# A change to a kernel

A Trainium2 kernel in Tile for eight cores. Each change is traced through the code before it is run; then its result is given, and at the end why.

## The inputs

From the reference program:

~~~python
kernel_name = 'mk_adj_preln_d4_adj_128_52b722'
~~~

The reference program's inputs, by name, type and shape, before any split over the cores:

~~~text
x: bfloat16 [3327, 128]
adj: bfloat16 [3327, 3327]
L0_gnn_Wq: bfloat16 [1024, 128]
L0_gnn_Wk: bfloat16 [1024, 128]
L0_gnn_Wv: bfloat16 [1024, 128]
L0_gnn_Wo: bfloat16 [128, 1024]
L1_gnn_embed: bfloat16 [128, 128]
L1_gnn_layer: bfloat16 [256, 128]
L1_gnn_embed_bias: bfloat16 [128]
L1_gnn_layer_bias: bfloat16 [128]
L2_gnn_weight: bfloat16 [128, 128]
L2_gnn_bias: bfloat16 [128]
L3_gnn_W_in: bfloat16 [128, 128]
L3_gnn_W_out: bfloat16 [128, 128]
~~~

## The kernel

This version passes the check below. Parts that the changes do not touch are left out, as marked.

~~~python
import math
import concourse.bass as bass
from concourse import mybir
from concourse.masks import make_identity
BF = mybir.dt.bfloat16
FP = mybir.dt.float32
A = mybir.AluOpType
F = mybir.ActivationFunctionType
AX = mybir.AxisListType
N = 3327
NB = 416
MT = 26
RL = 448
HS = 17
BLK = [(512 * i, 512) for i in range(6)] + [(3072, 256)]
GT = RL * 128 + 3328
SCALE = 128 ** -0.5
def input_shard_spec():
    return {}
def kernel(tc, ins, outs):
    nc = tc.nc
    x, adj, out = ins["x"], ins["adj"], outs[0]
    pid = nc.partition_id()
    def pool(name, bufs, **kw):
        cm = tc.tile_pool(name=name, bufs=bufs, **kw)
        return cm, cm.__enter__()
    dram_cm, dram = pool("dram", 1, space=bass.MemoryType.DRAM)
    const_cm, const = pool("const", 1)
    psS_cm, psS = pool("psS", 2, space=bass.MemoryType.PSUM)
    psA_cm, psA = pool("psA", 1, space=bass.MemoryType.PSUM)
    accs = [psA.tile([128, 512], FP, name=f"acc{i}") for i in range(2)]
    par = [0]
    qpl, kpl = (dram.tile([8, GT], BF, name=n) for n in ("qpl", "kpl"))
    vfl = dram.tile([GT * 8], BF, name="vfl")
    opl = dram.tile([9, 53376], FP, name="opl")
    edr = [dram.tile([8, 128, MT * w // 8], BF, name=f"edr{b}") for b, (_, w) in enumerate(BLK)]
    def S3(dt=FP):
        if dt == FP:
            return psS.tile([128, 3, 512], FP, name="S")
        return psS.tile([128, 3, 1024], BF, name="S")
    def aux(dt=FP):
        t = accs[1 - par[0]]
        return t[:] if dt == FP else t[:].bitcast(BF)
# ... lines 44 to 48 left out
    ident = const.tile([128, 128], BF, name="ident")
    WoT = const.tile([128, 8, 128], BF, name="WoT")
    xo = const.tile([104, 4, 128], BF, name="xo")
    x1 = const.tile([104, 4, 128], FP, name="x1")
    mhalf = const.tile([128, 4], FP, name="mhalf")
    att_cm, att = pool("att", 1)
    V_sb = att.tile([128, HS, MT, 9], BF, name="V_sb")
    kq_cm, kq = pool("kq", 2)
    eb_cm, ebp = pool("eb", 2)
    pb_cm, pb = pool("pb", 3)
    ob_cm, obp = pool("ob", 2)
    esh_cm, esp = pool("eshare", 1)
    an52, mine = {}, {}
    def eprep_load(b, eng=nc.sync):
        n0, w = BLK[b]
        r = w // 8
        an = esp.tile([64, 3328], BF, name="an52")
        nc.vector.memset(an[:r, 3327:3328], -30000.0)
        r0 = pid * r + n0
        if b < len(BLK) - 1:
            eng.dma_start(out=an[:r, :N], in_=adj[bass.ds(r0, r), :])
        else:
            eng.dma_start(out=an[:r - 1, :N], in_=adj[bass.ds(r0, r - 1), :])
            eng.dma_start(out=an[r - 1:r, :N], in_=adj[bass.ds(nc.s_assert_within(r0 + r - 1 - is7, 0, N - 1), 1), :])
        an52[b] = an
    def eprep_half(b, k):
        r = BLK[b][1] // 8
        st = {}
        def tr(i0, i1):
            if i0 == 0:
                st["ps"] = aux(BF)
                if k == 0:
                    mine[b] = esp.tile([128, MT, r], BF, name="mine")
            av = an52[b][:].rearrange("n (p t) -> n t p", t=MT)
            for i in range(i0, i1):
                nc.tensor.transpose(st["ps"][:, r * i:r * i + r], av[:r, 13 * k + i, :], ident[:r, :r])
        def ex():
            nc.scalar.activation(mine[b][:, 13 * k:13 * k + 13, :].rearrange("p t n -> p (t n)"), st["ps"][:, :13 * r], F.Exp, scale=2.0)
        return [lambda i=i: tr(i, min(i + 2, 13)) for i in range(0, 13, 2)] + [ex]
    def bcast(parts):
        with tc.collective(replica_groups=[list(range(8))], shared_outs=[p[0] for p in parts], sems=len(parts)) as cc:
            for p, recv in zip(parts, cc.sems):
                inc = cc.remote_dma_broadcast_einops(p[1], p[2], remote_sem=recv, repeat=p[3])
                cc.wait_inc(recv, inc if isinstance(inc, int) else 16, acquire=[p[0]])
    def flat(m):
        return m.rearrange("p t n -> p (t n)")
    def eprep_send(b):
        bcast([(edr[b][:], edr[b][:], flat(mine[b][:]), "R p f -> S R p f")])
    def new_E(b):
        r = BLK[b][1] // 8
        return ebp.tile([128, 8 * MT * 64], BF, name="E")[:, :8 * MT * r].rearrange("p (r t n) -> p r t n", r=8, t=MT)
    def load_E(b):
        E = new_E(b)
        nc.sync.dma_start(out=E.rearrange("p r t n -> p r (t n)"), in_=edr[b][:, :, :].rearrange("r p f -> p r f"))
        return E
    def load_heads(s):
        K = kq.tile([128, 3328], BF, name="K")
        Q = kq.tile([128, 3328], BF, name="Q")
        nc.vector.memset(K[:, 3327:3328], 0.0)
        nc.vector.memset(Q[:, 3327:3328], 0.0)
        Vr = kq.tile([128, 4, MT * 8], BF, name="Vr")
        nc.vector.memset(Vr[96:128, :, 200:208], 0.0)
        o = off0 + 3327 * 4 * s
        for g in range(4):
            nc.sync.dma_start(out=K[32 * g:32 * g + 8, :N], in_=kpl[:, bass.ds(o + 3327 * g, N)])
            nc.sync.dma_start(out=Q[32 * g:32 * g + 8, :N], in_=qpl[:, bass.ds(o + 3327 * g, N)])
        vv = vfl[bass.ds(o * 8, 4 * N * 8)].rearrange("(g f) -> g f", g=4)
        nc.sync.dma_start(out=Vr[:127, :, :], in_=vv[:, :127 * 208].rearrange("g (p f) -> p g f", p=127))
        nc.sync.dma_start(out=Vr[127:128, :, :200], in_=vv[None, :, 127 * 208:])
        nc.vector.tensor_copy(V_sb[:, 4 * s:4 * s + 4, :, 0:8], Vr[:].rearrange("p g (t e) -> p g t e", e=8))
        return K, Q
    with tc.tile_pool(name="pro", bufs=1) as pro, tc.tile_pool(name="pro2", bufs=3) as pro2, tc.tile_pool(name="pro3", bufs=6) as pro3:
        xr = pro.tile([112, 4, 128], BF, name="xr")
# ... lines 122 to 124 left out
        for wname in ("L0_gnn_Wk", "L0_gnn_Wq", "L0_gnn_Wv"):
            wn[wname] = pro2.tile([128, 8, 128], BF, name="wn")
# ... lines 127 to 129 left out
        z = pro.tile([128, 208], BF, name="z")
# ... lines 131 to 135 left out
        ps = S3(BF)
        for wi, wname in enumerate(("L0_gnn_Wk", "L0_gnn_Wq", "L0_gnn_Wv")):
            wt = pro.tile([128, 1024], BF, name=wname + "T")
# ... lines 139 to 145 left out
        hT = pro.tile([128, 4, 112], BF, name="hT")
        ps = aux(BF)
# ... lines 148 to 150 left out
        par[0] = 1
        for fn in eprep_half(0, 0):
            fn()
        E = new_E(0)
        m0 = mine[0]
        def store_nat(wi, a, nat):
            if wi < 2:
                dst = (kpl, qpl)[wi]
                nc.sync.dma_start(out=dst[:, 112 * a * 128:112 * (a + 1) * 128].rearrange("h (r w) -> r h w", w=128), in_=nat[:].rearrange("p (h w) -> p h w", h=8))
            else:
                nc.sync.dma_start(out=vfl[112 * a * 1024:112 * (a + 1) * 1024].rearrange("(r f) -> r f", f=1024), in_=nat[:])
        WN = ("L0_gnn_Wk", "L0_gnn_Wq", "L0_gnn_Wv")
        def project(a):
            for wi, wname in enumerate(WN):
                ps = S3()
                for hf in range(2):
                    nc.tensor.matmul(ps[:112, hf, :], hT[:, a, :], wT[wname][:, 512 * hf:512 * hf + 512], start=True, stop=True)
                nat = pro3.tile([112, 1024], BF, name="nat")
                if (3 * a + wi) % 2:
                    nc.vector.tensor_copy(nat[:].rearrange("p (b f) -> p b f", b=2), ps[:112, 0:2, :])
                else:
                    nc.scalar.copy(nat[:].rearrange("p (b f) -> p b f", b=2), ps[:112, 0:2, :])
                store_nat(wi, a, nat)
        project(0)
        project(1)
        par[0] = 0
        for fn in eprep_half(0, 1):
            fn()
        bcast([(E[:, :, 0:13, :], E[:, :, 0:13, :].rearrange("p r t n -> p r (t n)"), flat(m0[:, 0:13, :]), "R p f -> S p R f"),
               (E[:, :, 13:26, :], E[:, :, 13:26, :].rearrange("p r t n -> p r (t n)"), flat(m0[:, 13:26, :]), "R p f -> S p R f")])
        nc.gpsimd.memset(V_sb[:, :, :, 8:9], 1.0)
        KQ = load_heads(0)
        natq = {}
        def project_steps(a):
            steps = []
            for wi, wname in enumerate(WN):
                for hf in range(2):
                    def mm(wi=wi, wname=wname, hf=hf):
                        p = aux()
                        if hf == 0:
                            natq[wi] = pro3.tile([112, 1024], BF, name="nat")
                        nc.tensor.matmul(p[:112, :], hT[:, a, :], wT[wname][:, 512 * hf:512 * hf + 512], start=True, stop=True)
                        nc.vector.tensor_copy(natq[wi][:, 512 * hf:512 * hf + 512], p[:112, :])
                        if hf == 1:
                            store_nat(wi, a, natq[wi])
                    steps.append([mm, lambda: None])
            return steps
        def zero_tails():
            for dst in (qpl, kpl):
                nc.sync.dma_start(out=dst[:, RL * 128:].rearrange("h (p f) -> p h f", p=16), in_=z[:16, None, :].broadcast_to([16, 8, 208]))
            nc.sync.dma_start(out=vfl[RL * 1024:].rearrange("(p f) -> p f", p=128), in_=z[:])
        queue = []
        step_state = {"cur": [], "E": None, "KQ": None}
        def run_fill(left):
            cur = step_state["cur"]
            if not cur and queue:
                batch = queue[0]
                if callable(batch):
                    queue.pop(0)
                    batch()
                    return
                if len(batch) <= left:
                    queue.pop(0)
                    cur = step_state["cur"] = list(batch)
            if cur:
                cur.pop(0)()
        def attn(s, b, KQ, E):
            n0, w = BLK[b]
            r = w // 8
            acc = accs[par[0]]
            Kv = KQ[0][:].rearrange("e (p t) -> e t p", t=MT)
            Q = KQ[1]
            tw_ = 512 // w
            units = [(tp, h) for tp in range(MT // tw_) for h in range(4)]
            G = (len(units) + 2) // 3
            for gi in range(G):
                if gi >= 1:
                    run_fill(G - 1 - gi)
                grp = units[3 * gi:3 * gi + 3]
                L = len(grp)
                S = S3()
                for k, (tp, h) in enumerate(grp):
                    for j in range(tw_):
                        nc.tensor.matmul(S[:, k, w * j:w * j + w], Kv[32 * h:32 * h + 8, tw_ * tp + j, :], Q[32 * h:32 * h + 8, n0:n0 + w], start=True, stop=True)
                Pg = pb.tile([128, 3, 512], BF, name="Pg")
                nc.scalar.activation(Pg[:, :L, :], S[:, :L, :], F.Exp, scale=SCALE)
                Pm = pb.tile([128, 3, 512], BF, name="Pm")
                a = 0
                while a < L:
                    tp = grp[a][0]
                    e = a
                    while e < L and grp[e][0] == tp:
                        e += 1
                    for j in range(tw_):
                        nc.vector.tensor_tensor(
                            Pm[:, a:e, w * j:w * j + w].rearrange("p k (r n) -> p k r n", n=r), Pg[:, a:e, w * j:w * j + w].rearrange("p k (r n) -> p k r n", n=r),
                            E[:, None, :, tw_ * tp + j, :].broadcast_to([128, e - a, 8, r]), A.mult)
                    a = e
                for j in range(tw_):
                    for k, (tp, h) in enumerate(grp):
                        t = tw_ * tp + j
                        nc.tensor.matmul(acc[32 * h:32 * h + 9, :w], V_sb[:, 4 * s + h, t, :], Pm[:, k, w * j:w * j + w], start=(t == 0), stop=(t == MT - 1), tile_position=(0, 32 * h))
            ob = obp.tile([128, 512], FP, name="ob")
            nc.vector.tensor_copy(ob[:, :w], acc[:, :w])
            nn = min(w, N - n0)
            for g in range(4):
                o = 3327 * (4 * s + g) + n0
                nc.sync.dma_start(out=opl[:, o:o + nn], in_=ob[32 * g:32 * g + 9, :nn])
            par[0] ^= 1
        nblk = len(BLK)
        E1 = {}
        def send_direct(b):
            E1[b] = new_E(b)
            d = E1[b].rearrange("p r t n -> p r (t n)")
            bcast([(E1[b], d, flat(mine[b][:]), "R p f -> S p R f")])
        def store_E(b, E):
            nc.sync.dma_start(out=edr[b][:, :, :].rearrange("r p f -> p r f"), in_=E.rearrange("p r t n -> p r (t n)"))
        for b in range(nblk):
            queue.clear()
            if b == 0:
                queue += [lambda: eprep_load(1), lambda: None] + [eprep_half(1, 0), eprep_half(1, 1), lambda: send_direct(1), lambda: eprep_load(2)]
            if b == 1:
                queue += [lambda E=Eprev: store_E(0, E), eprep_half(2, 0), eprep_half(2, 1), lambda: eprep_send(2), lambda: eprep_load(3)]
                queue += project_steps(2)
                queue += [zero_tails]
            if b >= 2:
                if b == 2:
                    queue += [lambda E=Eprev: store_E(1, E)]
                if b + 1 < nblk:
                    queue += [eprep_half(b + 1, 0), eprep_half(b + 1, 1), lambda b=b: eprep_send(b + 1)]
                if b + 2 < nblk:
                    queue += [lambda b=b: eprep_load(b + 2)]
                if b == 2:
                    queue += project_steps(3)
                if b == 4:
                    queue += [lambda: step_state.__setitem__("KQ", load_heads(1))]
            Eprev = E
            attn(0, b, KQ, E)
            for q in queue:
                assert callable(q), (b, len(queue))
                q()
            if b == 0:
                E = E1[1]
            elif b + 1 < nblk:
                E = load_E(b + 1)
            else:
                E = load_E(0)
        KQ = step_state["KQ"]
    late_cm, late = pool("late", 1, side="right", reuse_waits="tile")
    adjT = late.tile([104, 32, NB], BF, name="adjT")
    adjc = late.tile([104, 32, NB], BF, name="adjc")
    ans = {}
    def own_rows(a):
        an = late.tile([104, 3328], BF, name="an")
        nc.vector.memset(an[:, 3327:3328], 0.0)
        if a < 3:
            nc.sync.dma_start(out=an[:, :N], in_=adj[bass.ds(pid * 416 + 104 * a, 104), :])
        else:
            nc.sync.dma_start(out=an[:103, :N], in_=adj[bass.ds(pid * 416 + 312, 103), :])
            nc.sync.dma_start(out=an[103:104, :N], in_=adj[bass.ds(lastrow, 1), :])
        ans[a] = an
    def adjT_piece(a, q):
        st = {}
        def tr(i):
            if i == 0:
                st["ps"] = aux(BF)
            nc.tensor.transpose(st["ps"][:104, 104 * i:104 * i + 104], ans[a][:, (q + i) * 104:(q + i) * 104 + 104], ident[:104, :104])
            if i == 7:
                nc.vector.tensor_copy(adjT[:, q:q + 8, 104 * a:104 * a + 104], st["ps"][:104, :832].rearrange("p (q n) -> p q n", q=8))
        return [lambda i=i: tr(i) for i in range(8)]
    def load_adjc():
        nc.gpsimd.memset(adjc[:, 31, :], 0.0)
        fl = ins["adj"][:, :].flatten()
        win = fl[bass.ds(pid * 416, 3326 * N)].rearrange("(m q) -> m q", q=N)
        nc.sync.dma_start(out=adjc[:, 0:31, :], in_=win[0:3224, 0:416].rearrange("(q p) n -> p q n", p=104))
        nc.sync.dma_start(out=adjc[:102, 31, :], in_=win[3224:3326, 0:416])
        nc.sync.dma_start(out=adjc[102:103, 31, 0:415], in_=fl[bass.ds(pid * 416 + 3326 * N, 415)][None, :])
    def load_wo():
        wo = late.tile([128, 128, 8], BF, name="wo", tag="wopx")
        nc.sync.dma_start(out=wo[:], in_=ins["L0_gnn_Wo"][:, :].rearrange("o (w h) -> o w h", h=8))
        for a in range(3):
            nc.sync.dma_start(out=xo[:, a, :], in_=x[bass.ds(pid * 416 + 104 * a, 104), :])
        nc.sync.dma_start(out=xo[:103, 3, :], in_=x[bass.ds(pid * 416 + 312, 103), :])
        nc.sync.dma_start(out=xo[103:104, 3, :], in_=x[bass.ds(lastrow, 1), :])
        wobox[0] = wo
    wobox = [None]
    def wo_steps():
        st = {}
        def tr(h):
            if h == 0:
                st["ps"] = aux(BF)
            nc.tensor.transpose(st["ps"][:, h * 128:h * 128 + 128], wobox[0][:, :, h], ident[:])
            if h == 7:
                nc.vector.tensor_copy(WoT[:].rearrange("p h w -> p (h w)"), st["ps"])
        return [lambda h=h: tr(h) for h in range(8)]
    lost = {}
    def l0_read(a):
        on = late.tile([104, 9, 128], FP, name="on")
        nc.sync.dma_start(out=on[:], in_=opl[:, bass.ds(pid * 16 + 104 * a * 128, 104 * 128)].rearrange("h (p w) -> p h w", w=128))
        rden = late.tile([104, 128], FP, name="rden")
        nc.vector.reciprocal(rden[:], on[:, 8, :])
        nn = late.tile([104, 8, 128], BF, name="nn")
        nc.vector.tensor_tensor(nn[:], on[:, 0:8, :], rden[:, None, :].broadcast_to([104, 8, 128]), A.mult)
        lost[a] = nn
    def l0_steps(a):
        st = {}
        def tr(h):
            if h == 0:
                st["ps"] = aux(BF)
            nc.tensor.transpose(st["ps"][:, 104 * h:104 * h + 104], lost[a][:, h, :], ident[:104, :104])
            if h == 7:
                st["OT"] = late.tile([128, 8, 104], BF, name="OT")
                nc.vector.tensor_copy(st["OT"][:].rearrange("p h r -> p (h r)"), st["ps"][:, :832])
        def mm(h):
            if h == 0:
                st["ps"] = aux()
            nc.tensor.matmul(st["ps"][:104, :128], st["OT"][:, h, :], WoT[:, h, :], start=(h == 0), stop=(h == 7))
            if h == 7:
                nc.vector.tensor_tensor(x1[:, a, :], xo[:, a, :], st["ps"][:104, :128], A.add)
        return [lambda h=h: tr(h) for h in range(8)] + [lambda h=h: mm(h) for h in range(8)]
    K4b = {}
    def load_extra():
        o = off0 + 3327 * 16
        K4 = late.tile([104, 3328], BF, name="an")
        nc.vector.memset(K4[:8, 3327:3328], 0.0)
        Q4 = late.tile([8, 128], BF, name="Q4")
        nc.sync.dma_start(out=K4[:8, :N], in_=kpl[:, bass.ds(o, N)])
        nc.sync.dma_start(out=Q4[:], in_=qpl[:, bass.ds(o, 128)])
        Vr = kq.tile([128, 4, MT * 8], BF, name="Vr")
        nc.sync.dma_start(out=Vr[:, 0, :], in_=vfl[bass.ds(o * 8, 3328 * 8)].rearrange("(p f) -> p f", p=128))
        nc.vector.tensor_copy(V_sb[:, 16, :, 0:8], Vr[:, 0, :].rearrange("p (t e) -> p t e", e=8))
        K4b[0] = (K4, Q4)
    def attn_extra(E):
        K4, Q4 = K4b[0]
        acc = accs[par[0]]
        Kv = K4[:8, :].rearrange("e (p t) -> e t p", t=MT)
        for t0 in range(0, MT, 12):
            nt = min(12, MT - t0)
            S = S3()
            Sf = S[:].rearrange("p b (u n) -> p (b u) n", n=128)
            for i in range(nt):
                nc.tensor.matmul(Sf[:, i, :], Kv[:, t0 + i, :], Q4[:, :], start=True, stop=True)
            Px = late.tile([128, 12, 128], BF, name="Px", tag="wopx")
            nc.scalar.activation(Px[:, :nt, :], Sf[:, :nt, :], F.Exp, scale=SCALE)
            for r in range(2):
                nc.vector.tensor_tensor(Px[:, :nt, 64 * r:64 * r + 64], Px[:, :nt, 64 * r:64 * r + 64], E[:, r, t0:t0 + nt, :], A.mult)
            for i in range(nt):
                t = t0 + i
                nc.tensor.matmul(acc[0:9, :128], V_sb[:, 16, t, :], Px[:, i, :], start=(t == 0), stop=(t == MT - 1), tile_position=(0, 0))
        ob = obp.tile([128, 512], FP, name="ob")
        nc.vector.tensor_copy(ob[0:32, :128], acc[0:32, :128])
        nc.sync.dma_start(out=opl[:, 53232:53360], in_=ob[0:9, :128])
        par[0] ^= 1
    tw = Tail(tc, ins, const)
    todo = [load_wo, wo_steps()]
    for a in range(4):
        todo += [lambda a=a: own_rows(a)] + [adjT_piece(a, 8 * q) for q in range(4)]
    todo += [load_adjc, load_extra, lambda: tw.weights(aux, ident, mhalf)]
    for s in range(1, 4):
        for b in range(nblk):
            queue.clear()
            Enext = {}
            last = s == 3 and b == nblk - 1
            if b == 1:
                queue.append(lambda s=s: l0_read(s - 1))
            if b == 2:
                queue.append(l0_steps(s - 1))
            if b == 3 and s < 3:
                queue.append(lambda s=s: step_state.__setitem__("KQ", load_heads(s + 1)))
            room = 34 if BLK[b][1] == 512 else 16
            used = sum(1 if callable(q) else len(q) for q in queue)
            while todo:
                c = 1 if callable(todo[0]) else len(todo[0])
                if used + c > room - 2 or (s == 1 and b == 0 and used + c > 10):
                    break
                queue.append(todo.pop(0))
                used += c
            if not last:
                Enext = load_E((b + 1) % nblk)
            attn(s, b, KQ, E)
            assert not queue and not step_state["cur"], (s, b, queue)
            if s == 3 and b == 0:
                attn_extra(E)
            if not last:
                E = Enext
        if s < 3:
            KQ = step_state["KQ"]
    assert not todo
    l0_read(3)
    for fn in l0_steps(3):
        fn()
    for cm in (esh_cm, ob_cm, pb_cm, eb_cm, kq_cm, att_cm):
        cm.__exit__(None, None, None)
    tw.run(out, S3, accs, ident, mhalf, x1, adjT, adjc)
    for cm in (late_cm, psA_cm, psS_cm, const_cm, dram_cm):
        cm.__exit__(None, None, None)
def layernorm_relu(nc, pool, xin, P, tag, mhalf):
    st = pool.tile([P, 4, 6], FP, name=tag + "st")
    ag = pool.tile([P, 4, 2], FP, name=tag + "ag")
# ... lines 450 to 453 left out
    ve = pool.tile([P, 4], FP, name=tag + "ve")
    nc.vector.tensor_scalar(ve[:], ag[:, :, 1], 1e-5, None, A.add)
    rstd = pool.tile([P, 4], FP, name=tag + "rstd")
    nc.gpsimd.tensor_tensor(rstd[:], ve[:], mhalf[:P, :], A.pow)
    y = pool.tile([P, 4, 128], FP, name=tag + "y")
    for a in range(4):
        nc.vector.tensor_scalar(y[:, a, :], xin[:, a, :], ag[:, a, 0:1], rstd[:, a:a + 1], A.subtract, A.mult)
    h = pool.tile([P, 4, 128], BF, name=tag + "h")
    nc.vector.tensor_scalar(h[:], y[:], 0.0, None, A.max)
    return h
class Tail:
    P = 104
    MAXT = 1.0 - 1e-6
    AT = 1.0 - 1e-7
    MN = 1.0 - 0.004
    def __init__(self, tc, ins, const):
        self.tc, self.nc, self.ins, self.const = tc, tc.nc, ins, const
        self.pool = const
        self.uid = 0
    def sm(self):
        self.uid += 1
        return self.pool.tile([self.P, 4], FP, name=f"s_{self.uid}")
    def big(self, n, d=FP):
        self.uid += 1
        return self.pool.tile([self.P, 4, 128], d, name=f"{n}_{self.uid}", tag=f"big_{n}")
    def ts(self, a, s1, s2, o0, o1=None):
        r = self.sm()
        if o1 is None:
            self.nc.vector.tensor_scalar(r[:], a[:], s1, None, o0)
        else:
            self.nc.vector.tensor_scalar(r[:], a[:], s1, s2, o0, o1)
        return r
    def tt(self, a, b, o=A.mult):
        r = self.sm()
        self.nc.vector.tensor_tensor(r[:], a[:], b[:], o)
        return r
    def stt(self, a, s, b, o0, o1):
        r = self.sm()
        self.nc.vector.scalar_tensor_tensor(r[:], a[:], s, b, o0, o1)
        return r
    def rec(self, a):
        r = self.sm()
        self.nc.vector.reciprocal(r[:], a[:])
        return r
    def bc(self, s):
        return s[:, :, None].broadcast_to([self.P, 4, 128])
    def b4(self, b):
        return b[:, None, :].broadcast_to([self.P, 4, 128])
    def y4(self, y):
        return y[:, 0:1].broadcast_to([self.P, 4])
    def rnorm(self, ss, floor):
        c = self.ts(ss, floor, None, A.max)
        r = self.sm()
        self.nc.gpsimd.tensor_tensor(r[:], c[:], self.mh[:self.P, :], A.pow)
        return r, self.tt(c, r)
    def act(self, v, f, **kw):
        r = self.sm()
        self.nc.scalar.activation(r[:], v[:], f, **kw)
        return r
    def preload(self, f, after):
        d = self.sm()
        self.nc.scalar.activation(d[:, 0:1], after[:, 0:1], f, bias=1.0, scale=0.0)
    def artanh2(self, v, hi):
        c = self.ts(v, hi, None, A.min)
        p = self.act(c, F.Ln, bias=1.0, scale=1.0)
        m = self.act(c, F.Ln, bias=1.0, scale=-1.0)
        return self.tt(p, m, A.subtract)
    def sumsq(self, a):
        r = self.sm()
        w = self.big("sqw")
        for i in range(4):
            self.nc.scalar.activation(w[:, i, :], a[:, i, :], F.Square, accum_out=r[:, i:i + 1])
        return r
    def dotb(self, a, b):
        w = self.big("dotw")
        self.nc.vector.tensor_tensor(w[:], a, self.b4(b), A.mult)
        r = self.sm()
        self.nc.vector.tensor_reduce(r[:], w[:], axis=AX.X, op=A.add)
        return r
    def mobius(self, ss, db, g, y2, eps, mul):
        t = self.stt(g, 2.0, db[:], A.mult, A.mult)
        x2 = self.tt(self.tt(g, g), ss)
        cA = self.stt(t, 1.0, self.y4(y2), A.add, A.add)
        d = self.stt(x2, y2[:, 0:1], t[:], A.mult, A.add)
        rd = self.rec(self.ts(d, 1.0, eps, A.add, A.max))
        cB = self.ts(x2, -1.0, 1.0, A.mult, A.add)
        gm = g if mul is None else self.tt(g, mul)
        return self.tt(self.tt(cA, gm), rd), self.tt(cB, rd)
    def lincomb(self, dst, o, c1, b, c2, plus=None):
        t2 = self.big("lc2")
        self.nc.vector.tensor_tensor(t2[:], self.b4(b), self.bc(c2), A.mult)
        if plus is not None:
            self.nc.vector.tensor_tensor(t2[:], t2[:], plus, A.add)
        for a in range(4):
            self.nc.vector.scalar_tensor_tensor(dst[:, a, :], o[:, a, :], c1[:, a:a + 1], t2[:, a, :], A.mult, A.add)
    def weights(self, aux, ident, mhalf):
        nc, const, P = self.nc, self.const, self.P
        self.mh = mhalf
        self.pool = const
        def load_w(name, rows):
            t = const.tile([128, rows // 128, 128], BF, name=name + "sb")
            nc.sync.dma_start(out=t[:], in_=self.ins[name][:, :].rearrange("(a p) d -> p a d", p=128))
            return t
        self.emb = load_w("L1_gnn_embed", 128)
        self.lay = load_w("L1_gnn_layer", 256)
        self.w3i = load_w("L3_gnn_W_in", 128)
        self.w3o = load_w("L3_gnn_W_out", 128)
        w2n = load_w("L2_gnn_weight", 128)
        self.w2T = const.tile([128, 128], BF, name="w2T")
        ps = aux(BF)
        nc.tensor.transpose(ps[:, 0:128], w2n[:, 0, :], ident[:])
        nc.vector.tensor_copy(self.w2T[:], ps[:, 0:128])
        def bias_row(name):
            b16 = const.tile([P, 128], BF, name=name + "b16")
            nc.sync.dma_start(out=b16[:], in_=self.ins[name][None, :].broadcast_to([P, 128]))
            b = const.tile([P, 128], FP, name=name + "b")
            nc.vector.tensor_copy(b[:], b16[:])
            return b, self.sq_row(b, name)
        self.be, self.be2 = bias_row("L1_gnn_embed_bias")
        self.bl, self.bl2 = bias_row("L1_gnn_layer_bias")
        b2, b22 = bias_row("L2_gnn_bias")
        b22p = self.sm()
        nc.vector.tensor_copy(b22p[:], self.y4(b22))
        r, n = self.rnorm(b22p, 1e-30)
        bs = self.tt(self.ts(self.act(n, F.Tanh), self.MN, None, A.min), r)
        self.hb = const.tile([P, 128], FP, name="hb")
        nc.vector.tensor_scalar(self.hb[:], b2[:], bs[:, 0:1], None, A.mult)
        self.hb2 = self.sq_row(self.hb, "hb")
    def sq_row(self, b, name):
        w = self.const.tile([self.P, 128], FP, name=name + "w")
        self.nc.vector.tensor_tensor(w[:], b[:], b[:], A.mult)
        y2 = self.const.tile([self.P, 1], FP, name=name + "y2")
        self.nc.vector.tensor_reduce(y2[:], w[:], axis=AX.X, op=A.add)
        return y2
    def run(self, out, S3, accs, ident, mhalf, x1, adjT, adjc):
        with self.tc.tile_pool(name="tail", bufs=1, reuse_waits="tile") as tp:
            self.pool = tp
            self.run_(out, S3, accs, ident, mhalf, x1, adjT, adjc, tp)
    def run_(self, out, S3, accs, ident, mhalf, x1, adjT, adjc, tp):
        nc, tc, P = self.nc, self.tc, self.P
        tt, ts, stt, rec, bc = self.tt, self.ts, self.stt, self.rec, self.bc
        def psum4():
            return S3()[:P, 0, :].rearrange("p (a d) -> p a d", a=4)
        def transpose4(src, name):
            ps = accs[0][:].bitcast(BF)
            for a in range(4):
                nc.tensor.transpose(ps[:, 104 * a:104 * a + 104], src[:, a, :], ident[:P, :P])
            t = tp.tile([128, 4, 104], BF, name=name)
            nc.vector.tensor_copy(t[:].rearrange("p a r -> p (a r)"), ps[:, 0:416])
            return t
        def gather(mine, name):
            every = tp.tile([P, 8, 512], BF, name="every" + name)
            with tc.collective(replica_groups=[list(range(8))], shared_outs=[every[:]], sems=1) as cc:
                (recv,) = cc.sems
                cc.remote_dma_broadcast_einops(every[:], mine[:].rearrange("p a d -> p (a d)"), remote_sem=recv, repeat="R p f -> S p R f")
                cc.wait_inc(recv, 16, acquire=[every[:]])
            return every
        def adj_mul(every, lhs):
            o = psum4()
            for a in range(4):
                for q in range(32):
                    nc.tensor.matmul(o[:, a, :], lhs[:, q, 104 * a:104 * a + 104], every[:, q // 4, (q % 4) * 128:(q % 4) * 128 + 128], start=(q == 0), stop=(q == 31))
            return o
        def hyper_out(o, mul2, half, b, y2, eps):
            ssr = self.sumsq(o)
            dbr = self.dotb(o, b)
            mul = ts(mul2, half, None, A.mult)
            ss = tt(tt(mul, mul), ssr)
            db = tt(mul, dbr)
            r, n = self.rnorm(ss, 1e-14)
            th = self.act(n, F.Tanh)
            self.preload(F.Ln, th)
            g = tt(th, r)
            return self.mobius(ss, db, g, y2, eps, mul)
# ... lines 628 to 633 left out
        r0, n0 = self.rnorm(ss0, 1e-14)
# ... lines 635 to 645 left out
        ones = tp.tile([104, 1], BF, name="ones")
# ... lines 647 to 676 left out
        x2 = tp.tile([P, 4, 128], FP, name="x2")
# ... lines 678 to 714 left out
        x3 = tp.tile([P, 4, 128], FP, name="x3")
# ... lines 716 to 720 left out
        for i, (lhs, w, rd) in enumerate(((adjT, self.w3i, res[0]), (adjc, self.w3o, res[1]))):
# ... lines 722 to 724 left out
            uT = tp.tile([128, NB], BF, name=f"uT{i}")
# ... lines 726 to 729 left out
            xn_ = tp.tile([P, 4, 128], FP if i == 0 else BF, name=f"xf{i}")
# ... lines 731 to 739 left out
~~~

## The check

Each version is built for the chip and then run in the instruction-level simulator with its race detector on. The run must end, and the outputs must be finite and agree with the reference within bounds. A version can fail by a data race, a semaphore race, a deadlock, NaN or inf, wrong values, a read of memory that it has not written, or a refusal by the build. The simulator fills memory that was never written with NaN and refuses most reads of bytes that still belong to an earlier tile. Tile gives a tile its slot at its first write; tiles of one tag take their slots in the order in which the code first writes them, while other ready work may be reordered; a deadlock over slots is found when the kernel is built. The race detector takes semaphore waits and drains, with what follows from them, as order. Queue order serves between TensorE's matmuls and transposes, except in the row-tile case below; on another engine it does not order a compute instruction's write after an earlier compute instruction's read, whatever the distance. It also counts as data races, when nothing orders them, two engines on one PSUM bank and 32-partition quadrant, reads included; two matmuls from different row tiles of one tiling mode into one bank and quadrant; and two Pool instructions in which different Q7 cores both read or both write the same 16 partitions, the cores being counted from each operand's start partition. A wait on an engine's compute instruction covers its earlier compute instructions. Most reads of SBUF or PSUM bytes last written under another tensor's name are refused, padding included.

## Change 1, to the kernel above

~~~diff
--- before.py
+++ after.py
@@ -193,109 +193,168 @@
                         nc.vector.tensor_copy(natq[wi][:, 512 * hf:512 * hf + 512], p[:112, :])
                         if hf == 1:
                             store_nat(wi, a, natq[wi])
-                    steps.append([mm, lambda: None])
+                    steps.append([mm, lambda: None, lambda: None])
             return steps
         def zero_tails():
             for dst in (qpl, kpl):
                 nc.sync.dma_start(out=dst[:, RL * 128:].rearrange("h (p f) -> p h f", p=16), in_=z[:16, None, :].broadcast_to([16, 8, 208]))
             nc.sync.dma_start(out=vfl[RL * 1024:].rearrange("(p f) -> p f", p=128), in_=z[:])
-        queue = []
-        step_state = {"cur": [], "E": None, "KQ": None}
-        def run_fill(left):
-            cur = step_state["cur"]
-            if not cur and queue:
-                batch = queue[0]
-                if callable(batch):
-                    queue.pop(0)
-                    batch()
-                    return
-                if len(batch) <= left:
-                    queue.pop(0)
-                    cur = step_state["cur"] = list(batch)
-            if cur:
-                cur.pop(0)()
-        def attn(s, b, KQ, E):
+        nblk = len(BLK)
+        blocks = [(s, b) for s in range(4) for b in range(nblk)]
+        blocks.insert(blocks.index((3, 0)) + 1, "extra")
+        cur = {"E": {}, "KQ": {}, "fill": [], "batch": []}
+        def put_ob(rows, w, stores):
+            ob = obp.tile([128, 512], FP, name="ob")
+            nc.vector.tensor_copy(ob[:rows, :w], accs[par[0]][:rows, :w])
+            for dst, src in stores:
+                nc.sync.dma_start(out=dst, in_=ob[src])
+        def block_groups(k):
+            s, b = blocks[k]
             n0, w = BLK[b]
             r = w // 8
-            acc = accs[par[0]]
-            Kv = KQ[0][:].rearrange("e (p t) -> e t p", t=MT)
-            Q = KQ[1]
+            acc = accs[k % 2]
             tw_ = 512 // w
             units = [(tp, h) for tp in range(MT // tw_) for h in range(4)]
             G = (len(units) + 2) // 3
-            for gi in range(G):
-                if gi >= 1:
-                    run_fill(G - 1 - gi)
+            def make(gi):
                 grp = units[3 * gi:3 * gi + 3]
                 L = len(grp)
-                S = S3()
-                for k, (tp, h) in enumerate(grp):
+                g = {}
+                def qk():
+                    K, Q = cur["KQ"][s]
+                    Kv = K[:].rearrange("e (p t) -> e t p", t=MT)
+                    S = g["S"] = S3()
                     for j in range(tw_):
-                        nc.tensor.matmul(S[:, k, w * j:w * j + w], Kv[32 * h:32 * h + 8, tw_ * tp + j, :], Q[32 * h:32 * h + 8, n0:n0 + w], start=True, stop=True)
-                Pg = pb.tile([128, 3, 512], BF, name="Pg")
-                nc.scalar.activation(Pg[:, :L, :], S[:, :L, :], F.Exp, scale=SCALE)
-                Pm = pb.tile([128, 3, 512], BF, name="Pm")
-                a = 0
-                while a < L:
-                    tp = grp[a][0]
-                    e = a
-                    while e < L and grp[e][0] == tp:
-                        e += 1
+                        for i, (tp, h) in enumerate(grp):
+                            nc.tensor.matmul(S[:, i, w * j:w * j + w], Kv[32 * h:32 * h + 8, tw_ * tp + j, :], Q[32 * h:32 * h + 8, n0:n0 + w], start=True, stop=True)
+                def soft():
+                    E = cur["E"][k]
+                    Pg = pb.tile([128, 3, 512], BF, name="Pg")
+                    nc.scalar.activation(Pg[:, :L, :], g["S"][:, :L, :], F.Exp, scale=SCALE)
+                    Pm = g["P"] = pb.tile([128, 3, 512], BF, name="Pm")
+                    a = 0
+                    while a < L:
+                        tp = grp[a][0]
+                        e = a
+                        while e < L and grp[e][0] == tp:
+                            e += 1
+                        for j in range(tw_):
+                            nc.vector.tensor_tensor(
+                                Pm[:, a:e, w * j:w * j + w].rearrange("p k (r n) -> p k r n", n=r), Pg[:, a:e, w * j:w * j + w].rearrange("p k (r n) -> p k r n", n=r),
+                                E[:, None, :, tw_ * tp + j, :].broadcast_to([128, e - a, 8, r]), A.mult)
+                        a = e
+                def pv():
                     for j in range(tw_):
-                        nc.vector.tensor_tensor(
-                            Pm[:, a:e, w * j:w * j + w].rearrange("p k (r n) -> p k r n", n=r), Pg[:, a:e, w * j:w * j + w].rearrange("p k (r n) -> p k r n", n=r),
-                            E[:, None, :, tw_ * tp + j, :].broadcast_to([128, e - a, 8, r]), A.mult)
-                    a = e
-                for j in range(tw_):
-                    for k, (tp, h) in enumerate(grp):
-                        t = tw_ * tp + j
-                        nc.tensor.matmul(acc[32 * h:32 * h + 9, :w], V_sb[:, 4 * s + h, t, :], Pm[:, k, w * j:w * j + w], start=(t == 0), stop=(t == MT - 1), tile_position=(0, 32 * h))
-            ob = obp.tile([128, 512], FP, name="ob")
-            nc.vector.tensor_copy(ob[:, :w], acc[:, :w])
-            nn = min(w, N - n0)
-            for g in range(4):
-                o = 3327 * (4 * s + g) + n0
-                nc.sync.dma_start(out=opl[:, o:o + nn], in_=ob[32 * g:32 * g + 9, :nn])
-            par[0] ^= 1
-        nblk = len(BLK)
-        E1 = {}
+                        for i, (tp, h) in enumerate(grp):
+                            t = tw_ * tp + j
+                            nc.tensor.matmul(acc[32 * h:32 * h + 9, :w], V_sb[:, 4 * s + h, t, :], g["P"][:, i, w * j:w * j + w], start=(t == 0), stop=(t == MT - 1), tile_position=(0, 32 * h))
+                    if gi == G - 1:
+                        nn = min(w, N - n0)
+                        put_ob(128, w, [(opl[:, 3327 * (4 * s + h) + n0:3327 * (4 * s + h) + n0 + nn], (slice(32 * h, 32 * h + 9), slice(0, nn))) for h in range(4)])
+                return dict(qk=qk, soft=soft, pv=pv, k=k, left=G - 1 - gi, first=gi == 0)
+            return [make(gi) for gi in range(G)]
+        def extra_groups(k):
+            acc = accs[k % 2]
+            def make(t0, nt):
+                g = {}
+                def qk():
+                    K4, Q4 = K4b[0]
+                    Kv = K4[:8, :].rearrange("e (p t) -> e t p", t=MT)
+                    g["S"] = S3()[:].rearrange("p b (u n) -> p (b u) n", n=128)
+                    for i in range(nt):
+                        nc.tensor.matmul(g["S"][:, i, :], Kv[:, t0 + i, :], Q4[:, :], start=True, stop=True)
+                def soft():
+                    E = cur["E"][k - 1]
+                    Pg = pb.tile([128, 12, 128], BF, name="Pg")
+                    nc.scalar.activation(Pg[:, :nt, :], g["S"][:, :nt, :], F.Exp, scale=SCALE)
+                    Pm = g["P"] = pb.tile([128, 12, 128], BF, name="Pm")
+                    for r in range(2):
+                        nc.vector.tensor_tensor(Pm[:, :nt, 64 * r:64 * r + 64], Pg[:, :nt, 64 * r:64 * r + 64], E[:, r, t0:t0 + nt, :], A.mult)
+                def pv():
+                    for i in range(nt):
+                        nc.tensor.matmul(acc[0:9, :128], V_sb[:, 16, t0 + i, :], g["P"][:, i, :], start=(t0 + i == 0), stop=(t0 + i == MT - 1), tile_position=(0, 0))
+                    if t0 + nt == MT:
+                        put_ob(32, 128, [(opl[:, 53232:53360], (slice(0, 9), slice(0, 128)))])
+                return dict(qk=qk, soft=soft, pv=pv, k=k, left=0, first=t0 == 0)
+            return [make(0, 12), make(12, 12), make(24, 2)]
+        K4b = {}
+        def run_fill(left):
+            batch = cur["batch"]
+            if not batch and cur["fill"]:
+                if callable(cur["fill"][0]):
+                    cur["fill"].pop(0)()
+                    return
+                if len(cur["fill"][0]) <= left:
+                    batch = cur["batch"] = list(cur["fill"].pop(0))
+            if batch:
+                batch.pop(0)()
+        def begin_block(k):
+            if k >= nblk - 1 and k + 1 < len(blocks):
+                nxt = k + 2 if blocks[k + 1] == "extra" else k + 1
+                if blocks[k] == "extra":
+                    return
+                cur["E"][nxt] = load_E(blocks[nxt][1])
+        pend = []
+        def run_blocks(ks, fills, drain):
+            def do_pv():
+                g = pend.pop(0)
+                par[0] = g["k"] % 2
+                if g["first"]:
+                    assert not cur["batch"], g["k"]
+                    cur["fill"] += fills(g["k"])
+                g["pv"]()
+                run_fill(g["left"])
+            for k in ks:
+                groups = extra_groups(k) if blocks[k] == "extra" else block_groups(k)
+                begin_block(k)
+                for g in groups:
+                    g["qk"]()
+                    g["soft"]()
+                    pend.append(g)
+                    if len(pend) > 3:
+                        do_pv()
+            if drain:
+                while pend:
+                    do_pv()
+        NOP = [lambda: None]
+        def store_E(b):
+            nc.sync.dma_start(out=edr[b][:, :, :].rearrange("r p f -> p r f"), in_=cur["E"][b].rearrange("p r t n -> p r (t n)"))
         def send_direct(b):
-            E1[b] = new_E(b)
-            d = E1[b].rearrange("p r t n -> p r (t n)")
-            bcast([(E1[b], d, flat(mine[b][:]), "R p f -> S p R f")])
-        def store_E(b, E):
-            nc.sync.dma_start(out=edr[b][:, :, :].rearrange("r p f -> p r f"), in_=E.rearrange("p r t n -> p r (t n)"))
-        for b in range(nblk):
-            queue.clear()
-            if b == 0:
-                queue += [lambda: eprep_load(1), lambda: None] + [eprep_half(1, 0), eprep_half(1, 1), lambda: send_direct(1), lambda: eprep_load(2)]
-            if b == 1:
-                queue += [lambda E=Eprev: store_E(0, E), eprep_half(2, 0), eprep_half(2, 1), lambda: eprep_send(2), lambda: eprep_load(3)]
-                queue += project_steps(2)
-                queue += [zero_tails]
-            if b >= 2:
-                if b == 2:
-                    queue += [lambda E=Eprev: store_E(1, E)]
-                if b + 1 < nblk:
-                    queue += [eprep_half(b + 1, 0), eprep_half(b + 1, 1), lambda b=b: eprep_send(b + 1)]
-                if b + 2 < nblk:
-                    queue += [lambda b=b: eprep_load(b + 2)]
-                if b == 2:
-                    queue += project_steps(3)
-                if b == 4:
-                    queue += [lambda: step_state.__setitem__("KQ", load_heads(1))]
-            Eprev = E
-            attn(0, b, KQ, E)
-            for q in queue:
-                assert callable(q), (b, len(queue))
-                q()
-            if b == 0:
-                E = E1[1]
-            elif b + 1 < nblk:
-                E = load_E(b + 1)
-            else:
-                E = load_E(0)
-        KQ = step_state["KQ"]
+            E = cur["E"][b]
+            bcast([(E, E.rearrange("p r t n -> p r (t n)"), flat(mine[b][:]), "R p f -> S p R f")])
+        cur["E"][0] = E
+        cur["E"][1] = new_E(1)
+        cur["KQ"][0] = KQ
+        def fetch(b):
+            cur["E"][b] = load_E(b)
+        def epr(b):
+            return [eprep_half(b, 0) + NOP * 2, eprep_half(b, 1) + NOP]
+        p2, p3 = project_steps(2), project_steps(3)
+        def fills0(k):
+            if k == 0:
+                return [lambda: eprep_load(1)] + NOP * 3 + epr(1) + [lambda: send_direct(1), lambda: eprep_load(2)]
+            if k == 1:
+                return [lambda: store_E(0)] + epr(2) + [lambda: eprep_send(2), lambda: eprep_load(3), lambda: fetch(2)] + p2[:3]
+            f = []
+            if k == 2:
+                f += [lambda: store_E(1)]
+            if k + 1 < nblk:
+                f += epr(k + 1) + [lambda: eprep_send(k + 1), lambda: fetch(k + 1)]
+            if k + 2 < nblk:
+                f += [lambda: eprep_load(k + 2)]
+            if k == 2:
+                f += p2[3:]
+            if k == 3:
+                f += p3[:3]
+            if k == 4:
+                f += p3[3:] + [zero_tails]
+            if k == 5:
+                f += [lambda: cur["KQ"].__setitem__(1, load_heads(1))]
+            return f
+        sched_cm = tc.manual_schedule(engines={mybir.EngineType.PE})
+        sched_cm.__enter__()
+        run_blocks(range(nblk), fills0, False)
+        assert not cur["batch"] and not any(isinstance(f, list) for f in cur["fill"]), cur["fill"]
     late_cm, late = pool("late", 1, side="right", reuse_waits="tile")
     adjT = late.tile([104, 32, NB], BF, name="adjT")
     adjc = late.tile([104, 32, NB], BF, name="adjc")
@@ -326,7 +385,7 @@
         nc.sync.dma_start(out=adjc[:102, 31, :], in_=win[3224:3326, 0:416])
         nc.sync.dma_start(out=adjc[102:103, 31, 0:415], in_=fl[bass.ds(pid * 416 + 3326 * N, 415)][None, :])
     def load_wo():
-        wo = late.tile([128, 128, 8], BF, name="wo", tag="wopx")
+        wo = late.tile([128, 128, 8], BF, name="wo", tag="wo")
         nc.sync.dma_start(out=wo[:], in_=ins["L0_gnn_Wo"][:, :].rearrange("o (w h) -> o w h", h=8))
         for a in range(3):
             nc.sync.dma_start(out=xo[:, a, :], in_=x[bass.ds(pid * 416 + 104 * a, 104), :])
@@ -368,7 +427,6 @@
             if h == 7:
                 nc.vector.tensor_tensor(x1[:, a, :], xo[:, a, :], st["ps"][:104, :128], A.add)
         return [lambda h=h: tr(h) for h in range(8)] + [lambda h=h: mm(h) for h in range(8)]
-    K4b = {}
     def load_extra():
         o = off0 + 3327 * 16
         K4 = late.tile([104, 3328], BF, name="an")
@@ -380,62 +438,33 @@
         nc.sync.dma_start(out=Vr[:, 0, :], in_=vfl[bass.ds(o * 8, 3328 * 8)].rearrange("(p f) -> p f", p=128))
         nc.vector.tensor_copy(V_sb[:, 16, :, 0:8], Vr[:, 0, :].rearrange("p (t e) -> p t e", e=8))
         K4b[0] = (K4, Q4)
-    def attn_extra(E):
-        K4, Q4 = K4b[0]
-        acc = accs[par[0]]
-        Kv = K4[:8, :].rearrange("e (p t) -> e t p", t=MT)
-        for t0 in range(0, MT, 12):
-            nt = min(12, MT - t0)
-            S = S3()
-            Sf = S[:].rearrange("p b (u n) -> p (b u) n", n=128)
-            for i in range(nt):
-                nc.tensor.matmul(Sf[:, i, :], Kv[:, t0 + i, :], Q4[:, :], start=True, stop=True)
-            Px = late.tile([128, 12, 128], BF, name="Px", tag="wopx")
-            nc.scalar.activation(Px[:, :nt, :], Sf[:, :nt, :], F.Exp, scale=SCALE)
-            for r in range(2):
-                nc.vector.tensor_tensor(Px[:, :nt, 64 * r:64 * r + 64], Px[:, :nt, 64 * r:64 * r + 64], E[:, r, t0:t0 + nt, :], A.mult)
-            for i in range(nt):
-                t = t0 + i
-                nc.tensor.matmul(acc[0:9, :128], V_sb[:, 16, t, :], Px[:, i, :], start=(t == 0), stop=(t == MT - 1), tile_position=(0, 0))
-        ob = obp.tile([128, 512], FP, name="ob")
-        nc.vector.tensor_copy(ob[0:32, :128], acc[0:32, :128])
-        nc.sync.dma_start(out=opl[:, 53232:53360], in_=ob[0:9, :128])
-        par[0] ^= 1
     tw = Tail(tc, ins, const)
-    todo = [load_wo, wo_steps()]
+    todo = [load_wo] + NOP * 4 + [wo_steps() + NOP * 2]
     for a in range(4):
-        todo += [lambda a=a: own_rows(a)] + [adjT_piece(a, 8 * q) for q in range(4)]
-    todo += [load_adjc, load_extra, lambda: tw.weights(aux, ident, mhalf)]
-    for s in range(1, 4):
-        for b in range(nblk):
-            queue.clear()
-            Enext = {}
-            last = s == 3 and b == nblk - 1
-            if b == 1:
-                queue.append(lambda s=s: l0_read(s - 1))
-            if b == 2:
-                queue.append(l0_steps(s - 1))
-            if b == 3 and s < 3:
-                queue.append(lambda s=s: step_state.__setitem__("KQ", load_heads(s + 1)))
-            room = 34 if BLK[b][1] == 512 else 16
-            used = sum(1 if callable(q) else len(q) for q in queue)
-            while todo:
-                c = 1 if callable(todo[0]) else len(todo[0])
-                if used + c > room - 2 or (s == 1 and b == 0 and used + c > 10):
-                    break
-                queue.append(todo.pop(0))
-                used += c
-            if not last:
-                Enext = load_E((b + 1) % nblk)
-            attn(s, b, KQ, E)
-            assert not queue and not step_state["cur"], (s, b, queue)
-            if s == 3 and b == 0:
-                attn_extra(E)
-            if not last:
-                E = Enext
-        if s < 3:
-            KQ = step_state["KQ"]
-    assert not todo
+        todo += [lambda a=a: own_rows(a)] + NOP * 4 + [adjT_piece(a, 8 * q) + NOP * 2 for q in range(4)]
+    todo += [load_adjc, load_extra, tw.load_weights] + NOP * 4 + [[lambda: tw.weights(aux, ident, mhalf)] + NOP * 2]
+    def fills1(k):
+        if blocks[k] == "extra":
+            return []
+        s, b = blocks[k]
+        f = []
+        if b == 1:
+            f += [lambda: l0_read(s - 1)] + NOP * 5
+        if b == 2:
+            f += [l0_steps(s - 1) + NOP]
+        if b == 3 and s < 3:
+            f += [lambda: cur["KQ"].__setitem__(s + 1, load_heads(s + 1))]
+        room = (34 if BLK[b][1] == 512 else 16) - sum(1 if callable(q) else len(q) for q in f) - 1
+        while todo:
+            c = 1 if callable(todo[0]) else len(todo[0])
+            if c > room:
+                break
+            f.append(todo.pop(0))
+            room -= c
+        return f
+    run_blocks(range(nblk, len(blocks)), fills1, True)
+    sched_cm.__exit__(None, None, None)
+    assert not todo and not cur["fill"] and not cur["batch"]
     l0_read(3)
     for fn in l0_steps(3):
         fn()
@@ -546,10 +575,8 @@
             self.nc.vector.tensor_tensor(t2[:], t2[:], plus, A.add)
         for a in range(4):
             self.nc.vector.scalar_tensor_tensor(dst[:, a, :], o[:, a, :], c1[:, a:a + 1], t2[:, a, :], A.mult, A.add)
-    def weights(self, aux, ident, mhalf):
+    def load_weights(self):
         nc, const, P = self.nc, self.const, self.P
-        self.mh = mhalf
-        self.pool = const
         def load_w(name, rows):
             t = const.tile([128, rows // 128, 128], BF, name=name + "sb")
             nc.sync.dma_start(out=t[:], in_=self.ins[name][:, :].rearrange("(a p) d -> p a d", p=128))
@@ -558,16 +585,22 @@
         self.lay = load_w("L1_gnn_layer", 256)
         self.w3i = load_w("L3_gnn_W_in", 128)
         self.w3o = load_w("L3_gnn_W_out", 128)
-        w2n = load_w("L2_gnn_weight", 128)
+        self.w2n = load_w("L2_gnn_weight", 128)
+        self.b16 = {}
+        for name in ("L1_gnn_embed_bias", "L1_gnn_layer_bias", "L2_gnn_bias"):
+            self.b16[name] = const.tile([P, 128], BF, name=name + "b16")
+            nc.sync.dma_start(out=self.b16[name][:], in_=self.ins[name][None, :].broadcast_to([P, 128]))
+    def weights(self, aux, ident, mhalf):
+        nc, const, P = self.nc, self.const, self.P
+        self.mh = mhalf
+        self.pool = const
         self.w2T = const.tile([128, 128], BF, name="w2T")
         ps = aux(BF)
-        nc.tensor.transpose(ps[:, 0:128], w2n[:, 0, :], ident[:])
+        nc.tensor.transpose(ps[:, 0:128], self.w2n[:, 0, :], ident[:])
         nc.vector.tensor_copy(self.w2T[:], ps[:, 0:128])
         def bias_row(name):
-            b16 = const.tile([P, 128], BF, name=name + "b16")
-            nc.sync.dma_start(out=b16[:], in_=self.ins[name][None, :].broadcast_to([P, 128]))
             b = const.tile([P, 128], FP, name=name + "b")
-            nc.vector.tensor_copy(b[:], b16[:])
+            nc.vector.tensor_copy(b[:], self.b16[name][:])
             return b, self.sq_row(b, name)
         self.be, self.be2 = bias_row("L1_gnn_embed_bias")
         self.bl, self.bl2 = bias_row("L1_gnn_layer_bias")
~~~

### Trace

1. Hunks in order.
   - `project_steps` batches grow to three entries.
   - `run_fill`, `attn` and the layer-0 loop give way to `block_groups`, `extra_groups`, `run_blocks`, `begin_block` and `fills0`. These touch psS tag "S" (2 slots of 3 banks), `accs`, pb tags "Pg" and "Pm" (3 slots each), "E" (2 slots), "K"/"Q" and "ob".
   - `tc.manual_schedule` is entered for PE.
   - `wo` gets its own tag. `K4b` moves up and `attn_extra` goes.
   - `todo` is padded with NOPs and `fills1` replaces the loop of layers 1 to 3.
   - `Tail.weights` is split into `load_weights` and `weights`.

2. Pipeline order. `pend.append(g)`, then `if len(pend) > 3: do_pv()`, gives q0 s0 q1 s1 q2 s2 q3 s3 p0, q4 s4 p1, and so on. Can Pm deadlock? Pm(3) is the fourth tile of a 3-slot tag, and its first write precedes p0 in the code. Its slot frees when p0 has read Pm(0). p0 stands on PE after q3. q3 needs the S slot of group 1, freed by exp(1), which needs only q1 and a free Pg slot. None of these needs Pm(3). DVE is outside `engines={mybir.EngineType.PE}`, so the write of Pm(3) is placed once the slot is free. In general p(g) needs mult(g), mult(g) needs p(g-3), and all are earlier in PE order. The chain descends, with no cycle.

3. S slots. q(g+2) takes the slot of q(g) and must wait for exp(g). Both are traced before it, and Pg(g) needs only mult(g-3). Closed. For w=256 the qk order is now j outer: bank 0 row tile h, bank 1 h+1, bank 2 h+2, then the same again for j=1. Each bank sees one row tile per group. A new row tile enters a bank only after exp has read it, a wait that covers the earlier matmuls. The extra head uses row tile 0 everywhere. No row-tile conflict appears.

4. Accumulators. Block k uses `accs[k % 2]`, and `par[0] = g["k"] % 2` is set before each pv, so `aux` gives the other bank. Up to three qk of block k+1 precede the last pv of block k, but qk touches only S. `put_ob` runs inside the last pv with the same par. Block k+1's fills then use acc k%2 after that copy in the code, and Tile orders it. (3,0) is index 21, extra 22, (3,1) 23: accs 1, 0, 1. Accs 1 is reused by block 23 after its put_ob at 21. The start flag for M=9 clears one quadrant, so the four heads stay independent; the Trainium skill's PSUM page states the region as bank by written quadrants. `put_ob(32, ...)` copies rows 9..31 without using them; the removed code copied the same rows of a bank that full-height transposes had filled by then. Whether lines 44 to 48 clear `accs` first is unseen.

5. Can a batch cross into the next block and transpose into a live accumulator? G is 35 for w=512 (104 units) and 18 for w=256 (52 units), with one fill call per pv. `eprep_half` has 7 transpose steps plus `ex`, so 8; with NOPs 10 and 9.
   - k=0: 1+3+19+1+1 = 25.
   - k=1: 1+19+1+1+1+9 = 32. Its last batch starts at call index 29 with left 5, at least 3.
   - k=2: 1+19+1+1+1+9 = 32.
   - k=3: 19+1+1+1+9 = 31.
   - k=4: 19+1+1+1+9+1 = 32.
   - k=5: 19+1+1+1 = 22.

   All fit. In `fills1` the total is at most 33 of 35, or 15 of 18. `l0_steps` plus a NOP is 17 in a 512 block. The assert `not cur["batch"]` holds, and the extra block has left=0 with nothing queued.

6. Is anything read by the early softs before it is set? Soft of block k+1 group 0 comes before pv index 32 of block k.
   - E1: `send_direct(1)` is call 24, index 23, so its collective write is traced first; `new_E(1)` upfront writes nothing.
   - E2: `fetch(2)` is call 23 of k=1. E3: call 22. E4 and E5: call 21.
   - K/Q 1: `load_heads(1)` at index 21 of block 5, which has 35 groups; 32 pv come before block 6's first qk.
   - K/Q 2 and 3: first fill of (s,3).

   Every key exists and every writer precedes.

7. E slots, two. E2 replaces E0: block 0's softs and `store_E(0)` (call 1 of k=1) come before `fetch(2)`. E3 replaces E1 after `store_E(1)`, call 1 of k=2. At k=5, `fetch(6)` loads index 6 into E4's slot after all block 4 softs. At k=21, `blocks[22] == "extra"` gives nxt=23; at 22 it returns; at 23 it loads 24 into E21's slot, after the extra softs that read `cur["E"][k - 1]`, E21. No tile is needed after its successor's first write in a way that blocks it. `edr[0]` and `edr[1]` are stored well before blocks 6 and 7 load them.

8. Other tags. "an52": `eprep_load(b+1)` always follows both halves of b. "mine": half (b,0) follows the send of b-1. "nat": `p2[:3]` ends at weight 1, half 0, and `p2[3:]` opens with weight 1, half 1, on the same `natq[1]`; p3 refills after. Late "an": each `own_rows` follows the four pieces of the previous one, and `load_extra` comes last.

9. `zero_tails` moves from block 1 to block 4. Do readers need it earlier? `load_heads(0)` spans off0..off0+13308, far below 448*128. Head 16 ends near off0+56559, and `load_extra` runs later anyway. `project(3)` also ends in block 4, before `load_heads(1)`. Closed by the order in `fills0`.

10. opl reads. `l0_read(0)` is a fill of (1,1), added before its first pv and run after it; (1,0)'s put_ob precedes that. It reads up to 13424, needing head 4 up to n=116, which (1,0) writes (512). The s=2 and s=3 overhangs are 120 and 124. `l0_read(3)` reaches 53360, written by the extra's 53232:53360.

11. `todo`: 15 + 180 + 10 = 205 calls. Layer 1 alone offers about 189 less waste, and layer 2 the rest, so `load_extra` and both weight steps precede block 22. `assert not todo` holds. `load_weights` writes `w2n` and `b16` before `weights` reads them, under the same tiles.

12. Names and space. `queue`, `step_state`, `attn` and `E1` have no remaining printed readers. `s` and `b` are locals of `fills1`, so the lambdas bind correctly. "wopx" was 3072 bytes (Px 12*128*2) and "wo" is 2048, so late shrinks. Extra Pg and Pm are 3072 bytes, equal to [3,512] bf16. `ob[src]` takes a tuple of slices.

13. The pro pools close with three pv pending and the schedule context open. Those pv read pb, `V_sb` and `accs`, none in pro. Late tiles reusing pro bytes wait on readers traced earlier (nat stores, `z` in k=4), none of which stands behind a later PE instruction.

14. No fault is established. The riskiest new access is the fourth Pm written ahead of the pv that frees its slot. It closes because `g["qk"]()` of that group needs only S, so PE reaches pv(g) regardless. Remaining doubt lies in the unprinted lines and in how the builder treats the PE order across pool exit. The forecast is a pass.

Verdict before the run: it passes the check (chance of passing: 82 in 100).

### Result

The version passed the check.

## Why change 1 passed

A near version produced NaN or inf:

~~~text
concourse.bass_interp.WorkerFailure: Worker process crashed during simulation: 1 (exit code 1), 2 (exit code 1), 3 (exit code 1), 4 (exit code 1), 5 (exit code 1), 6 (exit code 1), 7 (exit code 1), 8 (exit code 1)
Worker 1 raised bass_rust.NonfiniteError: edr2_120 has 1703936 nan elements, 100%
(The other workers' errors are in this exception's `raised`, and on stderr.)
~~~

From that version to this one:

~~~diff
--- before.py
+++ after.py
@@ -290,5 +290,5 @@
                 batch.pop(0)()
         def begin_block(k):
-            if k + 1 < len(blocks) and k + 1 not in cur["E"]:
+            if k >= nblk - 1 and k + 1 < len(blocks):
                 nxt = k + 2 if blocks[k + 1] == "extra" else k + 1
                 if blocks[k] == "extra":
@@ -326,4 +326,6 @@
         cur["E"][1] = new_E(1)
         cur["KQ"][0] = KQ
+        def fetch(b):
+            cur["E"][b] = load_E(b)
         def epr(b):
             return [eprep_half(b, 0) + NOP * 2, eprep_half(b, 1) + NOP]
@@ -333,10 +335,10 @@
                 return [lambda: eprep_load(1)] + NOP * 3 + epr(1) + [lambda: send_direct(1), lambda: eprep_load(2)]
             if k == 1:
-                return [lambda: store_E(0)] + epr(2) + [lambda: eprep_send(2), lambda: eprep_load(3)] + p2[:3]
+                return [lambda: store_E(0)] + epr(2) + [lambda: eprep_send(2), lambda: eprep_load(3), lambda: fetch(2)] + p2[:3]
             f = []
             if k == 2:
                 f += [lambda: store_E(1)]
             if k + 1 < nblk:
-                f += epr(k + 1) + [lambda: eprep_send(k + 1)]
+                f += epr(k + 1) + [lambda: eprep_send(k + 1), lambda: fetch(k + 1)]
             if k + 2 < nblk:
                 f += [lambda: eprep_load(k + 2)]
~~~

Tile orders conflicting accesses to one buffer as the code writes them, so a load written before the broadcast that fills its source reads memory nobody has written. The `cc.wait_inc` with `acquire=[p[0]]` holds back this core's accesses to that buffer that come later in the code, not one written before it, so it does not hold such a load. The ordering rule comes from Tile's dependency tracking; the message shows its effect.

The most fragile place is when E(2) to E(6) are loaded, because block k+1's first `qk` and `soft` now come while three `pv` of block k are pending. The near version's `if k + 1 < len(blocks) and k + 1 not in cur["E"]:` skips k=0, where E(1) exists. At k=1 it calls `load_E(2)` before block 1's first `pv` even adds its fills. `eprep_send(2)`, the only writer of edr[2], is call 21 of those fills (1+19+1). The message names `edr2_120` with 1703936 NaN elements, 100%, which is the whole tensor: 8·128·26·64.

Here `if k >= nblk - 1 and k + 1 < len(blocks):` leaves those loads to `fetch`. It stands after `eprep_send` in every batch: calls 21 then 23 for E(2), 21 then 22 for E(3), 20 then 21 for E(4), E(5) and E(6). All come before the next block's first `soft`, which precedes pv index 32. From k=6 on, since `nblk` is 7, `begin_block` loads buffers already filled: `store_E(0)` wrote edr[0] in block 1.

The trace in hindsight. Step 6 decides the case: its call numbers 23, 22 and 21 for `fetch` recount correctly and lie before pv index 32. It checked the keys of `cur["E"]`, though, and closed with "every writer precedes" without naming `eprep_send`; step 7 covers only edr[0] and edr[1]. So the near version's hazard was closed by assertion for edr[2] to edr[5], and edr[6] was not considered.

Step 14 ranked the fourth Pm as riskiest; that chain holds, and the build settles it. Step 4 left the rows 9..31 open on lines 44 to 48; the extra head is block 22 and uses `accs[0]`, where the printed 128-row transposes of block 1 cover those columns. The pool-exit doubt of steps 13 and 14 is also settled by the pass, not on a chip.

To carry over. When a software pipeline moves loads to the start of a block, check for each load that the code has already issued the broadcast or store that fills its source, not only that the loaded tile exists before its reader.
